# A change to a kernel

A Trainium2 kernel in raw Bass. Each change is traced through the code before it is run; then its result is given, and at the end why.

## The inputs

From the reference program:

~~~python
kernel_name = 'mk_adj_preln_d1_adj_r2_2b2e38'
_drawn_inputs = setup_inputs
def setup_inputs(seed: int=0):
    np.random.seed(seed)
    _w = jnp.asarray
    def _rec_inputs():
        import jax
        import jax.numpy as jnp
        _gk = jax.random.key(seed)
        x = -0.0002928 + 1 * jax.random.normal(jax.random.fold_in(_gk, 1), (4096, 256), jnp.float32)
        _a = jax.random.bernoulli(jax.random.fold_in(_gk, 2), 0.00390625, (4096, 4096))
        adj = _a.astype(jnp.int32)
        return (x, adj)
    x, adj = _rec_inputs()
    def _L0_gnn_setup():
        import jax, jax.numpy as jnp
        import numpy as np
        N = 4096
        IN_F = 256
        OUT_F = 256
        ALPHA = 0.2
        key = jax.random.key(seed)
        k1, k2, k3, k4, k5 = jax.random.split(key, 5)
        inp = jax.random.normal(k1, (N, IN_F), dtype=jnp.float32)
        adj = jax.random.randint(k2, (N, N), 0, 2, dtype=jnp.int32)
        W1 = jax.random.normal(k3, (IN_F, OUT_F), dtype=jnp.float32) * (1.0 / np.sqrt(IN_F))
        b1 = jnp.zeros((OUT_F,), dtype=jnp.float32)
        a = jax.random.normal(k4, (2 * OUT_F,), dtype=jnp.float32) * (1.0 / np.sqrt(2 * OUT_F))
        a1 = a[:OUT_F]
        a2 = a[OUT_F:]
        b2 = jnp.zeros((), dtype=jnp.float32)
        return {'inp': inp, 'adj': adj, 'W1': W1, 'b1': b1, 'a1': a1, 'a2': a2, 'b2': b2}
    _L0_gnn_all = _L0_gnn_setup()
    _L0_gnn_in = {k: v for k, v in _L0_gnn_all.items() if k in ('W1', 'b1', 'a1', 'a2', 'b2')}
    del _L0_gnn_all
    return {'x': x, 'adj': adj, 'L0_gnn_W1': _L0_gnn_in['W1'], 'L0_gnn_b1': _L0_gnn_in['b1'], 'L0_gnn_a1': _L0_gnn_in['a1'], 'L0_gnn_a2': _L0_gnn_in['a2'], 'L0_gnn_b2': _L0_gnn_in['b2']}
def setup_inputs(seed=0):
    import zlib
    import numpy as np
    out = dict(_drawn_inputs(seed))
    spreads = {'L0_gnn_b1': (0.0, 0.1)}
    factors = {}
    for name, (base, spread) in spreads.items():
        noise = np.random.default_rng([zlib.crc32(name.encode()), seed]).standard_normal(out[name].shape)
        drawn = base * np.exp(spread * noise) if base else spread * noise
        out[name] = jnp.asarray(drawn.astype(out[name].dtype))
    for name, factor in factors.items():
        out[name] = (out[name] * factor).astype(out[name].dtype)
    return out
~~~

## The kernel

This version passes the check below.

~~~python
from contextlib import ExitStack
import concourse.bass as bass
from concourse import mybir
P = 128
N = 4096
F = 256
KC = F // P
TILES = N // P
BANKS = 8
CW = BANKS * P
CHUNKS = N // CW
PAIRS = TILES // 2
SLOTS = 4
ROUNDS = PAIRS // SLOTS
GT = 4
GROUPS = TILES // GT
NORM_ACT = 2
HW = F + 2
EPS = 1e-5
SLOPE = 0.2
TOP = 70.0
HALF = 4
TINY = 2.0 ** -100
EARLY = 6 * GT
FIRST_ROUND, LAST_ROUND = 0, ROUNDS - 1
def pair_no(ic, r, c):
    return ic * PAIRS + r * SLOTS + c
def source(r, c):
    return r * (2 * SLOTS) + 2 * c
def ahead(ic, r, c, k):
    if c + k < SLOTS:
        return ic, r, c + k
    if r is LAST_ROUND:
        return ic + 1, 0, c + k - SLOTS
    return ic, r + 1, c + k - SLOTS
def at_least(n, least):
    return not isinstance(n, int) or n >= least
def build(nc, adj_t, x, W1, vectors, out):
    fp32, fp32r, i32 = mybir.dt.float32, mybir.dt.float32r, mybir.dt.int32
    ALU, ACT, AX = mybir.AluOpType, mybir.ActivationFunctionType, mybir.AxisListType
    ds = bass.ds
    x_v = x.rearrange("(t p) f -> p t f", p=P)
    out_v = out.rearrange("(t p) f -> p t f", p=P)
    ctx = ExitStack()
    with ctx:
        def sb(name, shape, dt=fp32):
            return ctx.enter_context(nc.sbuf_tensor(name, shape, dt))
        def over(name, shape, dt, host, skip=0):
            return nc.alloc_sbuf_tensor_at(name, shape, dt, offset=nc.lookup_mloc(host).addr + skip)
        def sem(name):
            return ctx.enter_context(nc.semaphore(name))
        hp_hi = sb("hp_hi", [P, TILES, HW], fp32r)
        hp_lo = sb("hp_lo", [P, TILES, HW], fp32r)
        h_raw = over("h_raw", [P, TILES, HW], fp32, hp_lo)
        R = sb("R", [P, N])
        adj_s = sb("adj_s", [P, SLOTS, 2, CW], i32)
        adj_w = adj_s[:, :, :, :].bitcast(fp32)
        w_hi = sb("w_hi", [P, SLOTS, 2, CW], fp32r)
        w_lo = sb("w_lo", [P, SLOTS, 2, CW], fp32r)
        y = sb("y", [P, BANKS, HW])
        e_s = sb("e_s", [P, HALF, F])
        o_s = sb("o_s", [P, BANKS, F])
        x_s = over("x_s", [P, TILES, F], fp32, w_lo)
        xn = over("xn", [P, 2, GT, F], fp32, w_hi, 2 * 2 * CW * 4)
        hnT = over("hnT", [P, 2, KC, GT * P], fp32r, w_hi, 3 * 2 * CW * 4)
        hnT_lo = over("hnT_lo", [P, 2, KC, GT * P], fp32r, w_hi, 2 * CW * 4)
        junk = over("junk", [P, 6, F], fp32, y)
        s1rep = over("s1rep", [P, 2, GT, P], fp32, e_s)
        hsrep = over("hsrep", [P, KC, P], fp32, o_s)
        vec = over("vec", [P, 3 * F + 1], fp32, o_s, KC * P * 4)
        W_lo = over("W_lo", [P, KC, HW], fp32r, o_s, KC * P * 4 + (3 * F + 8) * 4)
        W1x = over("W1x", [P, KC, HW], fp32, y, 6 * F * 4)
        x_end = adj_w[:, 0, :, :].rearrange("p s (b f) -> p (s b) f", f=F)
        e_end = y
        W_hi = sb("W_hi", [P, KC, HW], fp32r)
        b1x = sb("b1x", [P, HW])
        w1a1 = sb("w1a1", [P, KC])
        ident = sb("ident", [P, P])
        ones = sb("ones", [P, P])
        stats = sb("stats", [P, GROUPS, GT, 6])
        mom = sb("mom", [P, GROUPS, 4, GT])
        mean = sb("mean", [P, TILES])
        var = sb("var", [P, TILES])
        std = sb("std", [P, TILES])
        rstd = sb("rstd", [P, TILES])
        shift = sb("shift", [P, TILES])
        eps = sb("eps", [P, 1])
        ba = sb("ba", [P, 2])
        hs = sb("hs", [P, KC, GROUPS])
        hsum = sb("hsum", [P, KC])
        h_sum = sb("h_sum", [P, HW])
        h_tiny = sb("h_tiny", [P, HW], fp32r)
        ones64 = sb("ones64", [P, P], fp32r)
        gm = sb("gm", [P, 8])
        p = sb("p", [P, TILES])
        u = sb("u", [P, TILES])
        s2 = sb("s2", [P, TILES])
        cr = sb("cr", [P, TILES])
        cp = sb("cp", [P, TILES])
        rden = sb("rden", [P, BANKS])
        ps = ctx.enter_context(nc.psum_tensor("ps", [P, BANKS, 512], fp32))
        H0, S0 = 2, 6
        x_in = [sem(f"x_in{g}") for g in range(GROUPS)]
        w_in = sem("w_in")
        vec_in = sem("vec_in")
        adj_in = [sem(f"adj_in{s}") for s in range(SLOTS)]
        pool_c = sem("pool_c")
        pool_l = sem("pool_l")
        stat_ready = sem("stat_ready")
        rstd_ready = sem("rstd_ready")
        w1x_ready = sem("w1x_ready")
        g3_ready = sem("g3_ready")
        dve_c = sem("dve_c")
        const_ready = sem("const_ready")
        s1_ready = sem("s1_ready")
        var_ready = sem("var_ready")
        std_ready = sem("std_ready")
        xn_act = sem("xn_act")
        xn_ready = sem("xn_ready")
        tp_ready = sem("tp_ready")
        hn_ready = sem("hn_ready")
        hn_lo_ready = sem("hn_lo_ready")
        h_ready = sem("h_ready")
        h_kept = sem("h_kept")
        s_ready = sem("s_ready")
        s_kept = sem("s_kept")
        hsrep_ready = sem("hsrep_ready")
        hsum_ps = sem("hsum_ps")
        pmax_ready = sem("pmax_ready")
        pmaxT_ready = sem("pmaxT_ready")
        g1_ready = sem("g1_ready")
        g_ps = sem("g_ps")
        g_ready = sem("g_ready")
        c_ready = sem("c_ready")
        p_ready = sem("p_ready")
        u_ready = sem("u_ready")
        R_ready = sem("R_ready")
        ones_col = sem("ones_col")
        tiny_ready = sem("tiny_ready")
        prep_done = sem("prep_done")
        eps_ready = sem("eps_ready")
        hp_tile = sem("hp_tile")
        dve_y = sem("dve_y")
        dve_o = sem("dve_o")
        hp_first = sem("hp_first")
        hp_whole = sem("hp_whole")
        hp_pair = sem("hp_pair")
        hp_ready = sem("hp_ready")
        signed = sem("signed")
        masked = sem("masked")
        hi_ready = sem("hi_ready")
        lo_ready = sem("lo_ready")
        pe_done = sem("pe_done")
        bank_done = sem("bank_done")
        evacuated = sem("evacuated")
        hsum_kept = sem("hsum_kept")
        y_whole = sem("y_whole")
        y_ready = sem("y_ready")
        e_ready = sem("e_ready")
        xo_in = sem("xo_in")
        x_end_in = sem("x_end_in")
        summed = sem("summed")
        rd_end = sem("rd_end")
        e_end_ready = sem("e_end_ready")
        em_end = sem("em_end")
        elu_end = sem("elu_end")
        o_end = sem("o_end")
        o_last = sem("o_last")
        stored = sem("stored")
        stored_end = sem("stored_end")
        block = ctx.enter_context(nc.Block())
        @block.sync
        def _(sp):
            def load_nodes(g):
                sp.dma_start(x_s[:, g * GT:(g + 1) * GT, :], x_v[:, g * GT:(g + 1) * GT, :]).then_inc(x_in[g], 16)
            def load_adj(n, s):
                sp.dma_start(adj_s[:, s, :, :], adj_t[ds(n, 1), :, :, :].rearrange("a p s c -> p (a s) c"))\
                    .then_inc(adj_in[s], 16)
            def load_x(ic):
                sp.dma_start(o_s[:, :, :], x_v[:, ds(ic * BANKS, BANKS), :]).then_inc(xo_in, 16)
            def store(ic, hf):
                sp.wait_ge(summed, ic * 2 + hf + 2)
                sp.dma_start(out_v[:, ds(ic * BANKS + hf * HALF, HALF), :], o_s[:, hf * HALF:(hf + 1) * HALF, :])\
                    .then_inc(stored, 16)
            for g in range(GROUPS):
                load_nodes(g)
                if g == 3:
                    load_adj(0, 0)
            for s in range(1, SLOTS):
                load_adj(s, s)
            def chunk(ic, first=False, last=False):
                for r in range(ROUNDS):
                    for s in range(SLOTS):
                        n = pair_no(ic, r, s)
                        if not (last and r == LAST_ROUND):
                            sp.wait_ge(lo_ready, n + 1)
                            load_adj(n + SLOTS, s)
                        if not first and r in (2, 3) and s == 0:
                            store(ic - 1, r - 2)
                        if not last and (r, s) == (3, 3):
                            if not first:
                                sp.wait_ge(stored, ic * 32)
                            load_x(ic)
                        if last and (r, s) == (3, 0):
                            sp.wait_ge(lo_ready, n + 1)
                            sp.dma_start(x_end, x_v[:, (CHUNKS - 1) * BANKS:CHUNKS * BANKS, :]).then_inc(x_end_in, 16)
            chunk(0, first=True)
            with sp.Fori(1, CHUNKS - 1) as ic:
                chunk(ic)
            chunk(CHUNKS - 1, last=True)
            for ib in range(BANKS):
                if ib < BANKS - 1:
                    sp.wait_ge(o_end, ib + 1)
                else:
                    sp.wait_ge(o_last, 1)
                sp.dma_start(out_v[:, (CHUNKS - 1) * BANKS + ib, :], x_end[:, ib, :]).then_inc(stored_end, 16)
            sp.wait_ge(stored, (CHUNKS - 1) * 32)
            sp.wait_ge(stored_end, BANKS * 16)
        @block.gpsimd
        def _(pool):
            pool.memset(ones[:, :], 1.0).then_inc(pool_c, 1)
            pool.memset(ident[:, :], 0.0).then_inc(pool_c, 1)
            pool.wait_ge(pool_c, 2)
            pool.affine_select(out=ident[:, :], in_=ident[:, :], compare_op=ALU.not_equal, fill=1.0, base=0,
                               pattern=[[-1, P]], channel_multiplier=1).then_inc(pool_c, 1)
            links = [0]
            def link(ins):
                links[0] += 1
                ins.then_inc(pool_l, 1)
                pool.wait_ge(pool_l, links[0])
            def moments(g):
                pool.wait_ge(stat_ready, g + 1)
                st, mo = stats[:, g, :, :], mom[:, g, :, :]
                pool.tensor_tensor(mo[:, 0, :], st[:, :, 1], st[:, :, 4], ALU.add)
                pool.tensor_tensor(mo[:, 1, :], st[:, :, 1], st[:, :, 4], ALU.subtract)
                link(pool.tensor_tensor(mo[:, 2, :], st[:, :, 2], st[:, :, 5], ALU.add))
                pool.tensor_scalar(mean[:, g * GT:(g + 1) * GT], mo[:, 0, :], 0.5, None, ALU.mult)
                pool.tensor_tensor(mo[:, 3, :], mo[:, 1, :], mo[:, 1, :], ALU.mult)
                link(pool.tensor_scalar(mo[:, 2, :], mo[:, 2, :], 4.0 / F, None, ALU.mult))
                pool.tensor_tensor(var[:, g * GT:(g + 1) * GT], mo[:, 3, :], mo[:, 2, :], ALU.add).then_inc(var_ready, 1)
            def exponents(g):
                tiles = slice(g * GT, (g + 1) * GT)
                pool.wait_ge(h_kept, 2 * (g + 1))
                pool.tensor_scalar(cr[:, tiles], h_raw[:, tiles, F + 1], gm[:, 3:4], TOP, ALU.add, ALU.min)
                pool.tensor_copy(s2[:, tiles], h_raw[:, tiles, F])
                pool.tensor_scalar(cp[:, tiles], h_raw[:, tiles, F], -(1 - SLOPE), TOP, ALU.mult, ALU.min).then_inc(c_ready, 1)
            for g in range(4):
                moments(g)
            pool.wait_ge(g3_ready, 1)
            for g in range(GROUPS):
                if g + 4 < GROUPS:
                    moments(g + 4)
                exponents(g)
            def add_tiny(ic):
                pool.wait_ge(evacuated, ic * BANKS + BANKS)
                pool.tensor_tensor(y[:, :, :], y[:, :, :], h_sum[:, :].unsqueeze(1).broadcast_to([P, BANKS, HW]),
                                   ALU.add).then_inc(y_whole, 1)
            pool.wait_ge(prep_done, 1)
            for ic in range(CHUNKS - 1):
                add_tiny(ic)
            pool.wait_ge(x_end_in, 16)
            for ib in range(BANKS - 1):
                o = x_end[:, ib, :]
                pool.wait_ge(elu_end, ib + 1)
                pool.tensor_tensor(o, e_end[:, ib, 0:F], o, ALU.add).then_inc(o_end, 1)
        @block.scalar
        def _(act):
            act.dma_start(W1x[:, :, 0:F], W1.rearrange("(c p) f -> p c f", p=P)).then_inc(w_in, 16)
            act.dma_start(vec[:, :], vectors.partition_broadcast(P)).then_inc(vec_in, 16)
            def root(g):
                act.wait_ge(var_ready, g + 1)
                act.activation(std[:, g * GT:(g + 1) * GT], var[:, g * GT:(g + 1) * GT], ACT.Sqrt,
                               scale=0.25, bias=eps[:, 0:1]).then_inc(std_ready, 1)
            def normalise(g):
                act.wait_ge(rstd_ready, g + 1)
                if g >= 2:
                    act.wait_ge(tp_ready, KC * (g - 1))
                for t in range(NORM_ACT):
                    tile = g * GT + t
                    last = act.activation(xn[:, g % 2, t, :], x_s[:, tile, :], ACT.Identity,
                                          scale=rstd[:, tile:tile + 1], bias=shift[:, tile:tile + 1])
                last.then_inc(xn_act, 1)
            def relu_T(g):
                if g >= 2:
                    act.wait_ge(h_ready, 2 * (g - 1))
                for kc in range(KC):
                    act.wait_ge(tp_ready, KC * g + kc + 1)
                    act.activation(hnT[:, g % 2, kc, :], ps[:, kc, :], ACT.Relu,
                                   accum_out=hs[:, kc, g:g + 1]).then_inc(hn_ready, 1)
            def repeat_s1(g):
                if g >= 2:
                    act.wait_ge(s_ready, g - 1)
                act.wait_ge(c_ready, g + 1)
                act.activation(s1rep[:, g % 2, :, :],
                               cr[:, g * GT:(g + 1) * GT].unsqueeze(2).broadcast_to([P, GT, P]),
                               ACT.Copy).then_inc(s1_ready, 1)
            def keep_s(g):
                act.wait_ge(s_ready, g + 1)
                act.activation(R[:, g * GT * P:(g + 1) * GT * P], ps[:, S0 + g % 2, :], ACT.Copy).then_inc(s_kept, 1)
            def exp_R(ic):
                part = R[:, ds(ic * CW, CW)]
                act.activation(part, part, ACT.Exp).then_inc(R_ready, 1)
            def sign(ic, r, c):
                act.wait_ge(adj_in[c], (ic * ROUNDS + r + 1) * 16)
                act.activation(adj_w[:, c, :, :], adj_s[:, c, :, :], ACT.Sign).then_inc(signed, 1)
            def high(ic, r, c):
                n = pair_no(ic, r, c)
                act.wait_ge(masked, n + 1)
                if at_least(n, SLOTS):
                    act.wait_ge(pe_done, n - SLOTS + 1)
                act.activation(w_hi[:, c, :, :], adj_w[:, c, :, :], ACT.Relu).then_inc(hi_ready, 1)
            act.preload_act_table(ACT.Sqrt)
            act.wait_ge(eps_ready, 1)
            root(0)
            normalise(0)
            root(1)
            normalise(1)
            relu_T(0)
            sign(0, 0, 0)
            for g in range(GROUPS):
                if g + 1 < GROUPS:
                    relu_T(g + 1)
                if g == 0:
                    root(2)
                if g + 2 < GROUPS:
                    normalise(g + 2)
                if g + 3 < GROUPS:
                    root(g + 3)
                if g >= 1:
                    repeat_s1(g - 1)
                if g == 6:
                    act.wait_ge(c_ready, EARLY // GT)
                    act.activation(p[:, 0:EARLY], cp[:, 0:EARLY], ACT.Exp).then_inc(p_ready, 1)
                    act.wait_ge(s_kept, CW // (GT * P))
                    exp_R(0)
                if g >= 2:
                    keep_s(g - 2)
                if g == 7:
                    high(0, 0, 0)
                if g == 2:
                    sign(0, 0, 1)
            repeat_s1(GROUPS - 1)
            act.activation(p[:, EARLY:TILES], cp[:, EARLY:TILES], ACT.Exp).then_inc(p_ready, 1)
            act.wait_ge(g_ready, 1)
            act.activation(u[:, :], s2[:, :], ACT.Exp, bias=gm[:, 4:5]).then_inc(u_ready, 1)
            def hp_begin():
                for jb in range(2):
                    act.activation(hp_hi[:, jb, :], h_raw[:, jb, :], ACT.Copy, scale=u[:, jb:jb + 1]).then_inc(hp_tile, 1)
            def scale_h(r, c):
                for s in range(2):
                    rows = h_raw[:, ds(source(r, c) + s, 1), :]
                    last = act.activation(rows, rows, ACT.Copy, scale=u[:, ds(source(r, c) + s, 1)])
                last.then_inc(hp_whole, 1)
            def round_h(r, c):
                pair = ds(source(r, c), 2)
                act.wait_ge(hp_whole, pair_no(0, r, c))
                act.activation(hp_hi[:, pair, :], h_raw[:, pair, :], ACT.Copy).then_inc(hp_pair, 1)
            def evacuate(ic):
                act.wait_ge(summed, 2 * ic + 1)
                for ib in range(BANKS):
                    if ib < BANKS - 1:
                        act.wait_ge(bank_done, ic * (BANKS - 1) + ib + 1)
                    else:
                        act.wait_ge(pe_done, ic * PAIRS + PAIRS)
                    act.activation(y[:, ib, :], ps[:, ib, 0:HW], ACT.Copy).then_inc(evacuated, 1)
            def exp_y(ic, hf, js):
                for j in js:
                    ib = hf * HALF + j
                    act.activation(e_s[:, j, :].unsqueeze(1), y[:, ds(ib, 1), 0:F], ACT.Exp,
                                   scale=rden[:, ds(ib, 1)]).then_inc(e_ready, 1)
            def round_of(ic, r, first, last):
                inner = r is not FIRST_ROUND and r is not LAST_ROUND
                for c in range(SLOTS):
                    if first and not (r is LAST_ROUND and c == SLOTS - 1):
                        round_h(*ahead(ic, r, c, 1)[1:])
                    if first and not (r is LAST_ROUND and c >= SLOTS - 2):
                        scale_h(*ahead(ic, r, c, 2)[1:])
                    if inner and c == 1 and not first:
                        act.wait_ge(y_ready, ic)
                        act.wait_ge(summed, (ic - 1) * 2 + r)
                    if not (first and r is FIRST_ROUND and c == 0):
                        high(ic, r, c)
                    if r is FIRST_ROUND and c == 0 and not first:
                        evacuate(ic - 1)
                    if not (last and r is LAST_ROUND and c >= SLOTS - 2):
                        sign(*ahead(ic, r, c, 2))
                    if r is FIRST_ROUND and c == 2 and not last:
                        exp_R(ic + 1)
                    if inner and not first and c in (1, 2):
                        exp_y(ic - 1, r - 1, (2 * c - 2, 2 * c - 1))
            def chunk(ic, first=False, last=False):
                round_of(ic, FIRST_ROUND, first, last)
                with act.Fori(1, ROUNDS - 1) as r:
                    round_of(ic, r, first, last)
                round_of(ic, LAST_ROUND, first, last)
            act.wait_ge(ones_col, 1)
            act.wait_ge(u_ready, 1)
            hp_begin()
            scale_h(0, 1)
            keep_s(GROUPS - 2)
            keep_s(GROUPS - 1)
            act.wait_ge(s_kept, GROUPS)
            chunk(0, first=True)
            with act.Fori(1, CHUNKS - 1) as ic:
                chunk(ic)
            chunk(CHUNKS - 1, last=True)
            for ib in range(BANKS):
                act.wait_ge(rd_end, ib + 1)
                act.activation(e_end[:, ib, 0:F], ps[:, ib, 0:F], ACT.Exp, scale=rden[:, ib:ib + 1]).then_inc(e_end_ready, 1)
        @block.tensor
        def _(pe):
            def transposes(g, u):
                pe.wait_ge(xn_ready, g + 1)
                pe.wait_ge(xn_act, g + 1)
                for kc in range(KC):
                    if at_least(g, 1):
                        pe.wait_ge(hn_lo_ready, (g - 1) * KC + kc + 1)
                    for t in range(GT):
                        last = pe.transpose(ps[:, kc, t * P:(t + 1) * P], xn[:, u, t, kc * P:(kc + 1) * P],
                                            ident[:, :])
                    last.then_inc(tp_ready, 1)
            def project(g, u):
                pe.wait_ge(hn_lo_ready, g * KC + KC)
                for t in range(GT):
                    if at_least(g, 1) and t % (GT // 2) == 0:
                        pe.wait_ge(h_kept, 2 * g - 1 + t // (GT // 2))
                    acc, node = ps[:, H0 + t, 0:HW], slice(t * P, (t + 1) * P)
                    for kc in range(KC):
                        pe.matmul(acc, hnT[:, u, kc, node], W_hi[:, kc, :], start=kc == 0, stop=False)
                        pe.matmul(acc, hnT[:, u, kc, node], W_lo[:, kc, :], start=False, stop=False)
                        last = pe.matmul(acc, hnT_lo[:, u, kc, node], W_hi[:, kc, :], start=False, stop=kc == KC - 1)
                    if t % (GT // 2) == GT // 2 - 1:
                        last.then_inc(h_ready, 1)
            def spread(g, u):
                pe.wait_ge(s1_ready, g + 1)
                if at_least(g, 2):
                    pe.wait_ge(s_kept, g - 1)
                for t in range(GT):
                    last = pe.transpose(ps[:, S0 + u, t * P:(t + 1) * P], s1rep[:, u, t, :], ident[:, :])
                last.then_inc(s_ready, 1)
            pe.wait_ge(pool_c, 3)
            transposes(0, 0)
            pe.wait_ge(const_ready, 1)
            transposes(1, 1)
            project(0, 0)
            transposes(2, 0)
            project(1, 1)
            spread(0, 0)
            transposes(3, 1)
            project(2, 0)
            spread(1, 1)
            with pe.Fori(2, GROUPS // 2) as k:
                transposes(2 * k, 0)
                project(2 * k - 1, 1)
                spread(2 * k - 2, 0)
                transposes(2 * k + 1, 1)
                project(2 * k, 0)
                spread(2 * k - 1, 1)
            project(GROUPS - 1, 1)
            pe.wait_ge(hsrep_ready, 1)
            for kc in range(KC):
                last = pe.matmul(ps[:, 0, 0:F], hsrep[:, kc, :], W1x[:, kc, 0:F], start=kc == 0, stop=kc == KC - 1)
            last.then_inc(hsum_ps, 1)
            spread(GROUPS - 2, 0)
            pe.wait_ge(pmax_ready, 1)
            pe.transpose(ps[0:1, 1, 0:P], gm[:, 0:1], ident[:, :]).then_inc(pmaxT_ready, 1)
            pe.wait_ge(g1_ready, 1)
            pe.matmul(ps[:, H0, 0:1], ones[0:1, 0:P], gm[0:1, 1:2], start=True, stop=True).then_inc(g_ps, 1)
            spread(GROUPS - 1, 1)
            def add_tiny(ib):
                pe.matmul(ps[:, ib, 0:HW], ones64[:, :], h_tiny[:, :], start=False, stop=False)
            def pair(ic, m, b, first, begin=False):
                n = ic * PAIRS + m
                for part, w in ((0, w_hi), (1, w_lo)):
                    pe.wait_ge((hi_ready, lo_ready)[part], n + 1)
                    for s in range(2):
                        if first and part == 0:
                            if begin:
                                pe.wait_ge(hp_first, s + 1)
                            else:
                                pe.wait_ge(hp_ready, m)
                        hh = hp_hi[:, ds(2 * m + s, 1), :]
                        hl = hp_lo[:, ds(2 * m + s, 1), :]
                        for ib in range(BANKS):
                            acc = ps[:, ib, 0:HW].unsqueeze(1)
                            block_w = w[:, b, s, ib * P:(ib + 1) * P]
                            fresh = begin and part == 0 and s == 0
                            if fresh and first and ib >= S0:
                                pe.wait_ge(s_kept, GROUPS + ib - S0 - 1)
                            if fresh and not first:
                                pe.wait_ge(evacuated, (ic - 1) * BANKS + ib + 1)
                            last = pe.matmul(acc, block_w, hh, start=fresh, stop=False)
                            if part == 0:
                                pe.matmul(acc, block_w, hl, start=False, stop=False)
                last.then_inc(pe_done, 1)
            def last_pairs(ic, m, b, first, n, last_chunk=False):
                pe.wait_ge(lo_ready, ic * PAIRS + m + n)
                if last_chunk:
                    pe.wait_ge(prep_done, 1)
                if first:
                    pe.wait_ge(hp_ready, m + n - 1)
                for ib in range(BANKS):
                    acc = ps[:, ib, 0:HW].unsqueeze(1)
                    col = slice(ib * P, (ib + 1) * P)
                    if last_chunk:
                        add_tiny(ib)
                    for k in range(n):
                        for s in range(2):
                            hh = hp_hi[:, ds(2 * (m + k) + s, 1), :]
                            hl = hp_lo[:, ds(2 * (m + k) + s, 1), :]
                            end = k == n - 1 and s == 1
                            pe.matmul(acc, w_hi[:, b + k, s, col], hh, start=False, stop=False)
                            pe.matmul(acc, w_hi[:, b + k, s, col], hl, start=False, stop=False)
                            last = pe.matmul(acc, w_lo[:, b + k, s, col], hh, start=False, stop=end)
                    if ib < BANKS - 1:
                        last.then_inc(bank_done, 1)
                last.then_inc(pe_done, n)
            def chunk(ic, first=False, last=False, tail=1):
                for b in range(SLOTS):
                    pair(ic, b, b, first, begin=b == 0)
                with pe.Fori(1, ROUNDS - 1) as r:
                    for b in range(SLOTS):
                        pair(ic, r * SLOTS + b, b, first)
                for b in range(SLOTS - tail):
                    pair(ic, PAIRS - SLOTS + b, b, first)
                last_pairs(ic, PAIRS - tail, SLOTS - tail, first, tail, last)
            pe.wait_ge(hsum_kept, 1)
            chunk(0, first=True)
            with pe.Fori(1, CHUNKS - 1) as ic:
                chunk(ic)
            chunk(CHUNKS - 1, last=True, tail=2)
        @block.vector
        def _(dve):
            links = [0]
            def link(ins):
                links[0] += 1
                ins.then_inc(dve_c, 1)
                dve.wait_ge(dve_c, links[0])
            dve.sem_inc(summed, 1)
            dve.memset(eps[:, :], EPS).then_inc(eps_ready, 1)
            def statistics(g):
                dve.wait_ge(x_in[g], 16)
                for t in range(GT):
                    last = dve.bn_stats(stats[:, g, t, :], x_s[:, g * GT + t, :])
                last.then_inc(stat_ready, 1)
            def invert(g):
                tiles = slice(g * GT, (g + 1) * GT)
                dve.wait_ge(std_ready, g + 1)
                link(dve.reciprocal(rstd[:, tiles], std[:, tiles]))
                dve.scalar_tensor_tensor(shift[:, tiles], mean[:, tiles], -1.0, rstd[:, tiles], ALU.mult, ALU.mult)\
                    .then_inc(rstd_ready, 1)
            def normalise(g):
                if g >= 2:
                    dve.wait_ge(tp_ready, KC * (g - 1))
                for t in range(NORM_ACT, GT):
                    tile = g * GT + t
                    last = dve.tensor_scalar(xn[:, g % 2, t, :], x_s[:, tile, :], mean[:, tile:tile + 1],
                                             rstd[:, tile:tile + 1], ALU.subtract, ALU.mult)
                last.then_inc(xn_ready, 1)
            def low_T(g):
                if g >= 2:
                    dve.wait_ge(h_ready, 2 * (g - 1))
                for kc in range(KC):
                    dve.wait_ge(hn_ready, KC * g + kc + 1)
                    dve.scalar_tensor_tensor(hnT_lo[:, g % 2, kc, :], ps[:, kc, :], 0.0,
                                             hnT[:, g % 2, kc, :].bitcast(fp32), ALU.max, ALU.subtract)\
                        .then_inc(hn_lo_ready, 1)
            def keep_h(g):
                for hf in range(2):
                    dve.wait_ge(h_ready, 2 * g + hf + 1)
                    t0 = hf * GT // 2
                    dve.tensor_tensor(h_raw[:, g * GT + t0:g * GT + t0 + GT // 2, :], ps[:, H0 + t0:H0 + t0 + GT // 2, 0:HW],
                                      b1x[:, :].unsqueeze(1).broadcast_to([P, GT // 2, HW]), ALU.add).then_inc(h_kept, 1)
            def weights():
                dve.wait_ge(w_in, 16)
                dve.wait_ge(vec_in, 16)
                dve.tensor_copy(b1x[:, 0:F], vec[:, 2 * F:3 * F])
                dve.memset(b1x[:, F:HW], 0.0)
                for kc in range(KC):
                    for a, dst in ((0, w1a1[:, kc:kc + 1]), (1, W1x[:, kc, F:F + 1])):
                        last = dve.tensor_tensor_reduce(out=junk[:, 2 * kc + a, :], in0=W1x[:, kc, 0:F], in1=vec[:, a * F:(a + 1) * F],
                                                        scale=1.0, scalar=0.0, op0=ALU.mult, op1=ALU.add, accum_out=dst)
                link(last)
                for kc in range(KC):
                    last = dve.tensor_scalar(W1x[:, kc, F + 1:HW], w1a1[:, kc:kc + 1], 1 - SLOPE, None, ALU.mult)
                last.then_inc(w1x_ready, 1)
            def split_weights():
                dve.wait_ge(w1x_ready, 1)
                link(dve.tensor_copy(W_hi[:, :, :], W1x[:, :, :]))
                dve.tensor_tensor(W_lo[:, :, :], W1x[:, :, :], W_hi[:, :, :].bitcast(fp32), ALU.subtract).then_inc(const_ready, 1)
            def scalars():
                for a in range(2):
                    last = dve.tensor_tensor_reduce(out=junk[:, 4 + a, :], in0=vec[:, 2 * F:3 * F], in1=vec[:, a * F:(a + 1) * F], scale=1.0,
                                                    scalar=0.0, op0=ALU.mult, op1=ALU.add, accum_out=ba[:, a:a + 1])
                link(last)
                link(dve.tensor_tensor(gm[:, 6:7], ba[:, 0:1], ba[:, 1:2], ALU.add))
                dve.tensor_scalar(gm[:, 3:4], gm[:, 6:7], vec[:, 3 * F:3 * F + 1], 1 - SLOPE, ALU.add, ALU.mult).then_inc(g3_ready, 1)
            def mask(ic, r, c):
                n = pair_no(ic, r, c)
                dve.wait_ge(signed, n + 1)
                for s in range(2):
                    sgn = adj_w[:, c, s, :]
                    last = dve.scalar_tensor_tensor(sgn, R[:, ds(ic * CW, CW)], p[:, ds(source(r, c) + s, 1)], sgn,
                                                    ALU.max, ALU.mult)
                last.then_inc(masked, 1)
            def low(ic, r, c):
                n = pair_no(ic, r, c)
                dve.wait_ge(hi_ready, n + 1)
                if at_least(n, SLOTS):
                    dve.wait_ge(pe_done, n - SLOTS + 1)
                dve.scalar_tensor_tensor(w_lo[:, c, :, :], adj_w[:, c, :, :], 0.0, w_hi[:, c, :, :].bitcast(fp32),
                                         ALU.max, ALU.subtract).then_inc(lo_ready, 1)
            statistics(0)
            statistics(1)
            invert(0)
            normalise(0)
            weights()
            invert(1)
            normalise(1)
            split_weights()
            low_T(0)
            statistics(2)
            scalars()
            statistics(3)
            for g in range(GROUPS):
                if 0 < g < GROUPS - 2:
                    invert(g + 2)
                if g + 1 < GROUPS:
                    low_T(g + 1)
                if g == 0:
                    invert(2)
                if g + 2 < GROUPS:
                    normalise(g + 2)
                if g + 4 < GROUPS:
                    statistics(g + 4)
                if g == 4:
                    dve.wait_ge(pool_c, 3)
                    dve.memset(h_sum[:, F:F + 1], float(N))
                    link(dve.memset(h_sum[:, F + 1:HW], 0.0))
                    dve.tensor_scalar(ones64[:, :], ones[:, :], 1.0 / 64, None, ALU.mult)
                if g == 7:
                    dve.wait_ge(hn_ready, GROUPS * KC)
                    link(dve.reduce_sum(hsum[:, :], hs[:, :, :], AX.X))
                    for kc in range(KC):
                        last = dve.tensor_scalar(hsrep[:, kc, :], ones[:, :], hsum[:, kc:kc + 1], None, ALU.mult)
                    last.then_inc(hsrep_ready, 1)
                    dve.wait_ge(p_ready, 1)
                    dve.wait_ge(R_ready, 1)
                    mask(0, 0, 0)
                keep_h(g)
            dve.wait_ge(h_kept, 2 * GROUPS)
            dve.reduce_max(gm[:, 0:1], h_raw[:, :, F], AX.X).then_inc(pmax_ready, 1)
            dve.wait_ge(pmaxT_ready, 1)
            dve.reduce_max(gm[0:1, 1:2], ps[0:1, 1, 0:P], AX.X).then_inc(g1_ready, 1)
            dve.wait_ge(c_ready, GROUPS)
            dve.wait_ge(pmax_ready, 1)
            dve.memset(h_raw[:, :, F], 1.0)
            dve.memset(h_raw[:, :, F + 1], 0.0).then_inc(ones_col, 1)
            dve.wait_ge(hsum_ps, 1)
            dve.scalar_tensor_tensor(h_sum[:, 0:F], b1x[:, 0:F], float(N), ps[:, 0, 0:F], ALU.mult, ALU.add).then_inc(hsum_kept, 1)
            dve.wait_ge(g_ps, 1)
            dve.tensor_scalar(gm[:, 4:5], ps[:, H0, 0:1], -1.0, None, ALU.mult).then_inc(g_ready, 1)
            def tiny():
                dve.wait_ge(hsum_kept, 1)
                dve.tensor_scalar(h_sum[:, :], h_sum[:, :], TINY, None, ALU.mult).then_inc(tiny_ready, 1)
                rest = slice(P // 2, P)
                dve.wait_ge(tiny_ready, 1)
                dve.tensor_copy(h_tiny[:, :], h_sum[:, :]).then_inc(tiny_ready, 1)
                dve.wait_ge(tiny_ready, 2)
                dve.tensor_tensor(h_tiny[rest, :], h_sum[rest, :], h_tiny[rest, :].bitcast(fp32), ALU.subtract).then_inc(prep_done, 1)
            def invert_y(ic):
                dve.wait_ge(y_whole, ic + 1)
                dve.reciprocal(rden[:, :], y[:, :, F]).then_inc(y_ready, 1)
            def output(ic, hf):
                k = ic * 2 + hf
                dve.wait_ge(e_ready, (k + 1) * HALF)
                dve.tensor_scalar(e_s[:, :, :], e_s[:, :, :], 1.0, -1.0, ALU.min, ALU.add).then_inc(dve_y, 1)
                dve.wait_ge(dve_y, k + 1)
                for j in range(HALF):
                    ib = hf * HALF + j
                    last = dve.scalar_tensor_tensor(e_s[:, j, :].unsqueeze(1), y[:, ds(ib, 1), 0:F], rden[:, ds(ib, 1)],
                                                    e_s[:, j, :].unsqueeze(1), ALU.mult, ALU.max)
                last.then_inc(dve_o, 1)
                dve.wait_ge(xo_in, ic * 16 + 16)
                dve.wait_ge(dve_o, k + 1)
                o = o_s[:, ds(hf * HALF, HALF), :]
                dve.tensor_tensor(o, e_s[:, :, :], o, ALU.add).then_inc(summed, 1)
            def low_h(r, c):
                pair = ds(source(r, c), 2)
                dve.wait_ge(hp_pair, pair_no(0, r, c))
                dve.tensor_tensor(hp_lo[:, pair, :], h_raw[:, pair, :], hp_hi[:, pair, :].bitcast(fp32), ALU.subtract)\
                    .then_inc(hp_ready, 1)
            def round_of(ic, r, first, last):
                inner = r is not FIRST_ROUND and r is not LAST_ROUND
                for c in range(SLOTS):
                    end = last and r is LAST_ROUND
                    if not (end and c == SLOTS - 1):
                        mask(*ahead(ic, r, c, 1))
                    low(ic, r, c)
                    if first and not (r is LAST_ROUND and c == SLOTS - 1):
                        low_h(*ahead(ic, r, c, 1)[1:])
                    if first and r is FIRST_ROUND and c == 2:
                        tiny()
                    if r is FIRST_ROUND and c == 3 and not first:
                        invert_y(ic - 1)
                    if inner and c == 3 and not first:
                        output(ic - 1, r - 1)
                    if r is LAST_ROUND and c == 0 and not last:
                        dve.wait_ge(R_ready, ic + 2)
            def chunk(ic, first=False, last=False):
                round_of(ic, FIRST_ROUND, first, last)
                with dve.Fori(1, ROUNDS - 1) as r:
                    round_of(ic, r, first, last)
                round_of(ic, LAST_ROUND, first, last)
            for jb in range(2):
                dve.wait_ge(hp_tile, jb + 1)
                dve.scalar_tensor_tensor(hp_lo[:, jb, :], h_raw[:, jb, :], u[:, jb:jb + 1], hp_hi[:, jb, :].bitcast(fp32),
                                         ALU.mult, ALU.subtract).then_inc(hp_first, 1)
            dve.wait_ge(p_ready, 2)
            chunk(0, first=True)
            with dve.Fori(1, CHUNKS - 1) as ic:
                chunk(ic)
            chunk(CHUNKS - 1, last=True)
            def begin_end(ib):
                if ib < BANKS - 1:
                    dve.wait_ge(bank_done, (CHUNKS - 1) * (BANKS - 1) + ib + 1)
                else:
                    dve.wait_ge(pe_done, CHUNKS * PAIRS)
                dve.reciprocal(rden[:, ib:ib + 1], ps[:, ib, F:F + 1]).then_inc(rd_end, 1)
            dve.wait_ge(summed, 2 * CHUNKS - 1)
            dve.wait_ge(x_end_in, 16)
            begin_end(0)
            for ib in range(BANKS):
                if ib + 1 < BANKS:
                    begin_end(ib + 1)
                e = e_end[:, ib, 0:F]
                dve.wait_ge(e_end_ready, ib + 1)
                dve.tensor_scalar(e, e, 1.0, -1.0, ALU.min, ALU.add).then_inc(em_end, 1)
                dve.wait_ge(em_end, ib + 1)
                dve.scalar_tensor_tensor(e, ps[:, ib, 0:F], rden[:, ib:ib + 1], e, ALU.mult, ALU.max).then_inc(elu_end, 1)
                if ib == BANKS - 1:
                    o = x_end[:, ib, :]
                    dve.wait_ge(elu_end, BANKS)
                    dve.tensor_tensor(o, e, o, ALU.add).then_inc(o_last, 1)
def kernel(x, adj, L0_gnn_W1, L0_gnn_b1, L0_gnn_a1, L0_gnn_a2, L0_gnn_b2):
    import numpy as np
    import concourse.bacc as bacc
    from concourse.bass_utils import run_bass_kernel_spmd
    tiles = np.asarray(adj).reshape(CHUNKS, CW, PAIRS, 2, P).transpose(0, 2, 4, 3, 1)
    arrays = {
        "adj_t": np.ascontiguousarray(tiles.reshape(CHUNKS * PAIRS, P, 2, CW)),
        "x": np.ascontiguousarray(x),
        "W1": np.ascontiguousarray(L0_gnn_W1),
        "vectors": np.concatenate([np.ravel(a) for a in (L0_gnn_a1, L0_gnn_a2, L0_gnn_b1, L0_gnn_b2)]),
    }
    nc = bacc.Bacc("TRN2", target_bir_lowering=False, num_devices=1)
    args = [nc.dram_tensor(name, a.shape, mybir.dt.from_np(a.dtype), kind="ExternalInput").ap()
            for name, a in arrays.items()]
    out = nc.dram_tensor("out", (N, F), mybir.dt.float32, kind="ExternalOutput").ap()
    build(nc, *args, out)
    r = run_bass_kernel_spmd(nc, [arrays], core_ids=[0])
    return r.results[0]["out"]
~~~

## The check

Each version is built for the chip and then run in the instruction-level simulator with its race detector on. The run must end, and the outputs must be finite and agree with the reference within bounds. A version can fail by a data race, a semaphore race, a deadlock, NaN or inf, wrong values, a read of memory that it has not written, or a refusal by the build. The simulator fills memory that was never written with NaN and refuses most reads of bytes that still belong to an earlier tile.

## Change 1, to the kernel above

~~~diff
--- before.py
+++ after.py
@@ -72,6 +72,7 @@
         W1x = over("W1x", [P, KC, HW], fp32, y, 6 * F * 4)
         x_end = adj_w[:, 0, :, :].rearrange("p s (b f) -> p (s b) f", f=F)
         e_end = y
+        z_end_s = o_s
         W_hi = sb("W_hi", [P, KC, HW], fp32r)
         b1x = sb("b1x", [P, HW])
         w1a1 = sb("w1a1", [P, KC])
@@ -162,10 +163,10 @@
         summed = sem("summed")
         rd_end = sem("rd_end")
         e_end_ready = sem("e_end_ready")
-        em_end = sem("em_end")
-        elu_end = sem("elu_end")
+        x_less = sem("x_less")
+        z_end = sem("z_end")
+        xo_end = sem("xo_end")
         o_end = sem("o_end")
-        o_last = sem("o_last")
         stored = sem("stored")
         stored_end = sem("stored_end")
         block = ctx.enter_context(nc.Block())
@@ -209,10 +210,7 @@
                 chunk(ic)
             chunk(CHUNKS - 1, last=True)
             for ib in range(BANKS):
-                if ib < BANKS - 1:
-                    sp.wait_ge(o_end, ib + 1)
-                else:
-                    sp.wait_ge(o_last, 1)
+                sp.wait_ge(o_end, ib + 1)
                 sp.dma_start(out_v[:, (CHUNKS - 1) * BANKS + ib, :], x_end[:, ib, :]).then_inc(stored_end, 16)
             sp.wait_ge(stored, (CHUNKS - 1) * 32)
             sp.wait_ge(stored_end, BANKS * 16)
@@ -259,10 +257,8 @@
             for ic in range(CHUNKS - 1):
                 add_tiny(ic)
             pool.wait_ge(x_end_in, 16)
-            for ib in range(BANKS - 1):
-                o = x_end[:, ib, :]
-                pool.wait_ge(elu_end, ib + 1)
-                pool.tensor_tensor(o, e_end[:, ib, 0:F], o, ALU.add).then_inc(o_end, 1)
+            for ib in range(BANKS):
+                pool.tensor_scalar(x_end[:, ib, :], x_end[:, ib, :], -1.0, None, ALU.add).then_inc(x_less, 1)
         @block.scalar
         def _(act):
             act.dma_start(W1x[:, :, 0:F], W1.rearrange("(c p) f -> p c f", p=P)).then_inc(w_in, 16)
@@ -405,8 +401,8 @@
                 chunk(ic)
             chunk(CHUNKS - 1, last=True)
             for ib in range(BANKS):
-                act.wait_ge(rd_end, ib + 1)
-                act.activation(e_end[:, ib, 0:F], ps[:, ib, 0:F], ACT.Exp, scale=rden[:, ib:ib + 1]).then_inc(e_end_ready, 1)
+                act.wait_ge(z_end, ib + 1)
+                act.activation(e_end[:, ib, 0:F], z_end_s[:, ib, :], ACT.Exp).then_inc(e_end_ready, 1)
         @block.tensor
         def _(pe):
             def transposes(g, u):
@@ -721,27 +717,24 @@
             with dve.Fori(1, CHUNKS - 1) as ic:
                 chunk(ic)
             chunk(CHUNKS - 1, last=True)
-            def begin_end(ib):
+            def bank_end(ib):
                 if ib < BANKS - 1:
                     dve.wait_ge(bank_done, (CHUNKS - 1) * (BANKS - 1) + ib + 1)
                 else:
                     dve.wait_ge(pe_done, CHUNKS * PAIRS)
                 dve.reciprocal(rden[:, ib:ib + 1], ps[:, ib, F:F + 1]).then_inc(rd_end, 1)
+                z, o, e = z_end_s[:, ib, :], x_end[:, ib, :], e_end[:, ib, 0:F]
+                dve.wait_ge(rd_end, ib + 1)
+                dve.tensor_scalar(z, ps[:, ib, 0:F], rden[:, ib:ib + 1], None, ALU.mult).then_inc(z_end, 1)
+                dve.wait_ge(z_end, ib + 1)
+                dve.scalar_tensor_tensor(o, z, 0.0, o, ALU.max, ALU.add).then_inc(xo_end, 1)
+                dve.wait_ge(e_end_ready, ib + 1)
+                dve.wait_ge(xo_end, ib + 1)
+                dve.scalar_tensor_tensor(o, e, 1.0, o, ALU.min, ALU.add).then_inc(o_end, 1)
             dve.wait_ge(summed, 2 * CHUNKS - 1)
-            dve.wait_ge(x_end_in, 16)
-            begin_end(0)
+            dve.wait_ge(x_less, BANKS)
             for ib in range(BANKS):
-                if ib + 1 < BANKS:
-                    begin_end(ib + 1)
-                e = e_end[:, ib, 0:F]
-                dve.wait_ge(e_end_ready, ib + 1)
-                dve.tensor_scalar(e, e, 1.0, -1.0, ALU.min, ALU.add).then_inc(em_end, 1)
-                dve.wait_ge(em_end, ib + 1)
-                dve.scalar_tensor_tensor(e, ps[:, ib, 0:F], rden[:, ib:ib + 1], e, ALU.mult, ALU.max).then_inc(elu_end, 1)
-                if ib == BANKS - 1:
-                    o = x_end[:, ib, :]
-                    dve.wait_ge(elu_end, BANKS)
-                    dve.tensor_tensor(o, e, o, ALU.add).then_inc(o_last, 1)
+                bank_end(ib)
 def kernel(x, adj, L0_gnn_W1, L0_gnn_b1, L0_gnn_a1, L0_gnn_a2, L0_gnn_b2):
     import numpy as np
     import concourse.bacc as bacc
~~~

### Trace

1. The diff, hunk by hunk.
- `z_end_s = o_s`: a second Python name for the `[P, BANKS, F]` tensor `o_s`.
- Semaphores: `em_end`, `elu_end`, `o_last` go; `x_less`, `z_end`, `xo_end` come. The count is unchanged.
- SP tail: each bank store waits `o_end >= ib + 1`, for all 8 banks.
- Pool tail: the adds go; 8 in-place `x_end[:, ib, :] - 1` follow `x_end_in`, each raising `x_less`.
- ACT tail: waits `z_end`, reads `z_end_s[:, ib, :]` instead of PSUM, writes `e_end` (= `y`).
- DVE tail: `bank_end` writes `rden`, `z` (in `o_s`) and `o` (in `x_end`), and reads `ps[:, ib]` and `e`. The wait on `x_end_in` becomes `x_less >= 8`.

2. Users of `o_s` near the end. CHUNKS = 4096/1024 = 4, PAIRS = 16, ROUNDS = 4.
- `load_x(ic)` writes it for ic = 0, 1, 2 at (r, s) = (3, 3); the last chunk has none.
- `output(ic, hf)` on DVE reads and writes `o_s[:, ds(hf * HALF, HALF), :]` and raises `summed`.
- `store(ic, hf)` on SP reads `o_s[:, hf * HALF:(hf + 1) * HALF, :]` by DMA and raises `stored` by 16.
- New: `dve.tensor_scalar(z, ps[:, ib, 0:F], ...)` writes `o_s[:, ib, :]` for ib = 0..7.

3. Counts of `summed`. It starts at 1 (`dve.sem_inc(summed, 1)`). `output(0,0)` gives 2, `output(0,1)` 3, then 4 and 5 for ic = 1, then 6 and 7 for ic = 2. `dve.wait_ge(summed, 2 * CHUNKS - 1)` is 7, so DVE's own writes of `o_s` have finished before `bank_end(0)`. That closes the same-engine write-after-write.

4. Is the DMA read of `o_s` finished before `z` is written? In chunk 3, SP issues `store(2, 0)` at r = 2, s = 0 (waits `summed >= 6`) and `store(2, 1)` at r = 3, s = 0 (waits `summed >= 7`). These take `stored` from 64 to 80 and 96.
- The waits on `stored` are `sp.wait_ge(stored, ic * 32)` before `load_x` (32 for ic = 1, 64 for ic = 2, none in the last chunk) and the final `sp.wait_ge(stored, (CHUNKS - 1) * 32)` = 96.
- The final wait comes after the 8 end stores, so after `o_end`, so after every write of `z`.
- DVE's waits in the tail are `summed`, `x_less`, `bank_done`/`pe_done`, `rd_end`, `z_end`, `e_end_ready` and `xo_end`. None is `stored`.

5. Does a chain through another DMA order it? Two candidates exist.
- `x_less >= 8` follows Pool's `x_end_in >= 16`, and the `x_end` load is issued on SP right after `store(2, 1)` and `sp.wait_ge(lo_ready, 61)` (n = 48 + 12 = 60).
- `load_adj` for n = 57, 58, 59 (pairs 61 to 63) is issued after `store(2, 0)`, and leads through `sign`, `mask`, `low` and `pe_done` to `bank_end`.

Both chains rest on a later DMA finishing on the same queue, with no wait on `stored` between the two issues. The Trainium skill, DMA: Bandwidth & Descriptors, says completion is not FIFO per issuing engine, and that the order a kernel author has is the completion semaphore; sharing a queue or engine does not replace it. It does note that on one engine's queue a completed later descriptor implies earlier reads are done. Both transfers span 128 partitions and 16 engines, so on the chip the old bytes would very likely be read in time. That is queue behaviour, and no semaphore edge runs from either store to DVE. `store(2, 0)` reads `o_s[:, 0:4, :]` and `bank_end(0)` writes `o_s[:, 0, :]`; `store(2, 1)` reads banks 4..7, which `bank_end(4..7)` write. Finding: a write-after-read on `o_s` that no wait orders. The earlier tail never wrote `o_s`, so it needed no such wait.

6. Pool's new work on `x_end`. This is slot 0 of `adj_w`, loaded after `lo_ready >= 61`, which is the last read of that slot. `pool.wait_ge(x_end_in, 16)` orders load before subtract. The eight instructions touch disjoint banks in SBUF only, which is legal for GpSimd. DVE first touches `o` after `x_less >= 8`, the full count. All increments come from Pool. Closed by that wait.

7. `bank_end` by hand.
- ib = 0: waits `bank_done >= 3*7 + 1 = 22`. PE raises 7 per chunk, so 22 is bank 0 of chunk 3.
- ib = 3: waits for 25.
- ib = 7: waits `pe_done >= 64`, met by the last `then_inc(pe_done, n)` with n = 2.
- `rd_end >= ib + 1` orders `rden` before its use as a pointer scalar.
- `z_end >= ib + 1` orders `z` before both its readers.
- `xo_end >= ib + 1` orders the two updates of `o`.
- `e_end_ready >= ib + 1` orders `e`.

Each semaphore has one incrementing engine and reaches 8. `o_end` now comes from DVE alone, 8 times, matching SP's waits 1..8. No cycle forms: ACT needs `z_end`, which DVE raises before it waits on `e_end_ready`.

8. Older readers of `rden` and `y`. `exp_y(2, ...)` on ACT reads both. It raises `e_ready` to 24, and `output(2, 1)` waits for `(5 + 1) * 4 = 24` before `summed` reaches 7. DVE's reads of `y` in `output` precede `dve_o` and `summed`. ACT's write of `e_end` follows `z_end`, which follows `summed >= 7`. Pool's `add_tiny(2)` precedes `y_whole`, `invert_y(2)` and `output`. Both buffers are free in time.

9. PSUM and operands. ACT no longer reads `ps` in the tail, so only DVE reads bank ib, after PE's stop on that bank, while PE writes later banks. The Trainium skill, PSUM — Partial Sum Buffer, allows one tensor input from PSUM per VectorE instruction; `tensor_scalar` has one, plus an SBUF pointer scalar. The two `scalar_tensor_tensor` calls have fp32 SBUF inputs of `[128, 256]`, all starting at partition 0. `z` is written before any read under the name `o_s`.

10. Values. The old form is x + max(z, min(e^z, 1) - 1). The new form is (x - 1) + max(z, 0) + min(e^z, 1). For z > 0 this is x + z; for z <= 0 it is x + e^z - 1. The two agree up to rounding near 1e-7. `z` is a weighted mean of rows of h and stays small, so `Exp` is finite.

11. Weighing. Steps 6 to 10 close on printed waits, and values, counts and operands hold. Step 5 stays open on every schedule, because the missing edge is structural. The first unordered access is the write of `o_s[:, 0, :]` in `bank_end(0)` against the read by `store(2, 0)`, followed by banks 4..7 against `store(2, 1)`. The remaining doubt is a detector that credits same-queue DMA order, in which case the version would pass. The forecast is a data race on `o_s`.

Verdict before the run: it fails with a data race (chance of passing: 17 in 100).

### Result

The version passed the check.

## Why change 1 passed

A near version failed with a data race:

~~~text
PsumBankConflict: PSUM bank conflict (core 0): Activation READ(ps) and the earlier DVE READ(ps) both use PSUM bank 0, partitions 0-31, and nothing orders them: the earlier instruction is DVE instruction #382 and engine Activation is only synchronized with DVE instructions through #381.
[cut]
~~~

From that version to this one:

~~~diff
--- before.py
+++ after.py
@@ -73,4 +73,5 @@
         x_end = adj_w[:, 0, :, :].rearrange("p s (b f) -> p (s b) f", f=F)
         e_end = y
+        z_end_s = o_s
         W_hi = sb("W_hi", [P, KC, HW], fp32r)
         b1x = sb("b1x", [P, HW])
@@ -164,5 +165,5 @@
         e_end_ready = sem("e_end_ready")
         x_less = sem("x_less")
-        up_end = sem("up_end")
+        z_end = sem("z_end")
         xo_end = sem("xo_end")
         o_end = sem("o_end")
@@ -401,6 +402,6 @@
             chunk(CHUNKS - 1, last=True)
             for ib in range(BANKS):
-                act.wait_ge(rd_end, ib + 1)
-                act.activation(e_end[:, ib, 0:F], ps[:, ib, 0:F], ACT.Exp, scale=rden[:, ib:ib + 1]).then_inc(e_end_ready, 1)
+                act.wait_ge(z_end, ib + 1)
+                act.activation(e_end[:, ib, 0:F], z_end_s[:, ib, :], ACT.Exp).then_inc(e_end_ready, 1)
         @block.tensor
         def _(pe):
@@ -723,9 +724,9 @@
                     dve.wait_ge(pe_done, CHUNKS * PAIRS)
                 dve.reciprocal(rden[:, ib:ib + 1], ps[:, ib, F:F + 1]).then_inc(rd_end, 1)
-                part, o, e = e_s[:, ib % HALF, :], x_end[:, ib, :], e_end[:, ib, 0:F]
+                z, o, e = z_end_s[:, ib, :], x_end[:, ib, :], e_end[:, ib, 0:F]
                 dve.wait_ge(rd_end, ib + 1)
-                dve.tensor_scalar(part, ps[:, ib, 0:F], rden[:, ib:ib + 1], 0.0, ALU.mult, ALU.max).then_inc(up_end, 1)
-                dve.wait_ge(up_end, ib + 1)
-                dve.tensor_tensor(o, part, o, ALU.add).then_inc(xo_end, 1)
+                dve.tensor_scalar(z, ps[:, ib, 0:F], rden[:, ib:ib + 1], None, ALU.mult).then_inc(z_end, 1)
+                dve.wait_ge(z_end, ib + 1)
+                dve.scalar_tensor_tensor(o, z, 0.0, o, ALU.max, ALU.add).then_inc(xo_end, 1)
                 dve.wait_ge(e_end_ready, ib + 1)
                 dve.wait_ge(xo_end, ib + 1)
~~~

The easiest break was PSUM in the tail. In the near version ACT's `Exp` on `ps[:, ib, 0:F]` and DVE's `tensor_scalar(part, ps[:, ib, 0:F], ...)` both waited only on `rd_end`. The message shows two unordered reads of bank 0; #381 is likely the `reciprocal`, #382 likely that `tensor_scalar`. The Trainium skill, PSUM — Partial Sum Buffer, agrees: two engines reading one bank and quadrant collide. The original kernel held DVE's second read behind `e_end_ready`. Here ACT waits `act.wait_ge(z_end, ib + 1)` and reads `z_end_s` in SBUF, so DVE alone reads `ps`.

The second risk is `z` overwriting `o_s` while `store(2, 0)` and `store(2, 1)` read it; no wait on `stored` that counts these two stores precedes that write. SP issues the `x_end` load after both stores. Pool waits for the full 16 of `x_end_in`, and DVE waits `x_less >= 8` before `bank_end(0)`. The Trainium skill, DMA: Bandwidth & Descriptors, states that a completed later descriptor on one engine's queue means earlier ones have finished reading. All three transfers span 128 partitions, so 16 engines, and the full count covers every ring. That the detector credits this chain is likely; no run isolates it, and the chip is not run.

The trace in hindsight. Step 5 went wrong. It found the chain through `x_end_in` and `x_less`, cited the rule on finished reads, then dismissed it: "That is queue behaviour, and no semaphore edge runs from either store to DVE." It assumed that only a wait on `stored` could order the access. The warning that completion is not FIFO concerns transfers on fewer engines. The hazard here was a write after a DMA's read of its source, the case the rule covers. The printed code showed it: `store(ic - 1, r - 2)` precedes the `x_end` load on SP, all over 128 partitions, and `pool.wait_ge(x_end_in, 16)` takes the full count.

Step 11's "stays open on every schedule" is therefore false. The counts of steps 3, 4, 7 and 8 (7, 96, 22, 64, 24) recount correctly. Step 9 rightly noted that ACT no longer reads `ps` in the tail, though it did not name the collision of two readers.

To carry over. When a change overwrites a buffer that an earlier DMA only reads, check whether the writer follows the full completion count of a later DMA from the same queue that covers the same engines; that orders the earlier DMA's reads. When a tail lets ACT and DVE both read one PSUM bank, check that a wait separates the two reads.
